# A change to a kernel

A Trainium2 kernel in raw Bass. Each change is traced through the code before it is run; then its result is given, and at the end why.

## The inputs

From the reference program:

~~~python
kernel_name = 'mk_macaron_d1_jaxref_r8_110c62'
~~~

The reference program's inputs, by name, type and shape:

~~~text
L0_attn_hidden_states: float32 [1, 2048, 128]
L0_attn_Wq: float32 [128, 128]
L0_attn_Wk: float32 [128, 128]
L0_attn_Wv: float32 [128, 128]
L0_attn_Wg: float32 [128, 128]
L0_attn_Wo: float32 [128, 128]
L0_attn_sk_w1: float32 [128, 16]
L0_attn_sk_w2: float32 [16, 256]
L0_attn_sk_b2: float32 [256]
L0_attn_sv_w1: float32 [128, 16]
L0_attn_sv_w2: float32 [16, 256]
L0_attn_sv_b2: float32 [256]
L0_attn_gnorm_w: float32 [32]
L0_ffn_shared_gate: float32 [256, 128]
L0_ffn_shared_up: float32 [256, 128]
L0_ffn_shared_down: float32 [128, 256]
L0_ffn_gate_w: float32 [8, 128, 256]
L0_ffn_up_w: float32 [8, 128, 256]
L0_ffn_down_w: float32 [8, 256, 128]
L0_ffn_router_w: float32 [8, 128]
L0_ffn_routing_bias: float32 [8]
~~~

## The kernel

This version passes the check below. Parts that the changes do not touch are left out, as marked.

~~~python
from contextlib import ExitStack
import numpy as np
import concourse.bass as bass
from concourse import mybir
ALU = mybir.AluOpType
ACT = mybir.ActivationFunctionType
F32 = mybir.dt.float32
F16 = mybir.dt.float16
BF16 = mybir.dt.bfloat16
U32 = mybir.dt.uint32
AX_X = mybir.AxisListType.X
P = 128
T = 2048
D = 128
NC = T // P
GT = 4
NG = NC // GT
GW = GT * P
ER = 8
E = ER + 1
I = 256
IH = I // P
EW = 3 * I
H = 4
DK = D // H
M = 64
LOW = 16
HM = H * M
EPS = 1e-5
CLAMP = 32.0
SLOT_ROWS = 6 * LOW + 2
STACK = 3 * DK
STACK_AT = H * STACK + 2 * DK
XS = 64.0
# ... lines 35 to 41 stand in the diff
LAST = [max(s for s in range(SPF) if FIRST[s][1] == g) for g in range(NG)]
PREP = [IH * LAST[0] + 6, IH * LAST[0] + 16, IH * LAST[2] + 6]
RING = 4
BY_POOL = 2
C_ID = 0
C_TRI = C_ID + P
C_REST = C_TRI + P
C_LOW = C_REST + P
C_PART = C_LOW + 1
C_HEAD = C_PART + 1
C_IOTA = C_HEAD + H
# ... lines 53 to 58 stand in the diff
    angle = np.arange(T, dtype=np.float32)[:, None] * inv.astype(np.float32)[None, :]
    row = np.arange(P)
    out = np.zeros((P, C_END), np.float32)
    out[:, C_ID:C_ID + P] = np.eye(P)
    out[:, C_TRI:C_TRI + P] = row[:, None] <= row[None, :]
    out[:, C_REST:C_REST + P] = row[:, None] > row[None, :]
    out[:, C_LOW] = (row // (2 * LOW) == 1) | (row == 6 * LOW + 1)
    out[:, C_PART] = 1 - 2 * out[:, C_LOW]
    out[:, C_HEAD:C_HEAD + H] = row[:, None] // DK == np.arange(H)[None, :]
# ... lines 68 to 72 left out
def macaron_kernel(nc, x_in, consts, w_ffn, w_router, router_bias, w_qkvg, w_low, w_slots, w_out, gnorm, out):
    x_d = x_in.rearrange("(g c p) d -> g p c d", p=P, c=GT)
    out_d = out.rearrange("(g c p) d -> g p c d", p=P, c=GT)
    with ExitStack() as ctx:
# ... lines 77 to 91 left out
        wlow = sb("wlow", [P, 2 * LOW])
        wqkvg_hi = sb("wqkvg_hi", [P, 4 * D], F16)
        wqkvg_lo = sb("wqkvg_lo", [P, 4 * D], F16)
        wlow_hi = sb("wlow_hi", [P, 3, 2 * LOW], F16)
        wlow_lo = sb("wlow_lo", [P, 3, 2 * LOW], F16)
# ... lines 97 to 99 left out
        zero16 = sb("zero16", [P, HM + 4 * DK], F16)
# ... lines 101 to 104 left out
        stats = sb("stats", [P, NG, GT, 6])
        mv = sb("mv", [P, NG, GT, 2])
        rstd = sb("rstd", [P, NG, GT])
        shift = sb("shift", [P, NG, GT])
        zeros = sb("zeros", [P, GT])
        xn = sb("xn", [P, 2, GT, D])
# ... lines 111 to 122 left out
        gate_s = sb("gate_s", [P, IH, GW])
        h32 = sb("h32", [P, RING, GW])
        h_hi = sb("h_hi", [P, NG, IH, GW], F16)
        h_lo = sb("h_lo", [P, NG, IH, GW], F16)
# ... lines 127 to 138 left out
        state_raw = sb("state_raw", [P, HM + 4 * DK])
        blocks = sb("blocks", [P, HM + 4 * DK])
        state = sb("state", [P, 2, HM + 2 * 2 * DK])
# ... lines 142 to 158 left out
        o_var = sb("o_var", [P, H])
        o_rstd = sb("o_rstd", [P, H])
        var_e = sb("var_e", [P, NC])
        power = sb("power", [P, NC])
        o2 = sb("o2", [P, D])
        o3 = sb("o3", [P, D])
# ... lines 165 to 174 stand in the diff
        qk_t_ps = qk_ps[:, :].bitcast(F16)
        logit_ps, o_ps = s_ps[:, 0:HM], c_ps[:, 0:P]
        vslot_t_ps, proj_ps = vturn_ps[:, 0:HM], vturn_ps[:, HM:2 * HM]
        o_t_ps, y_ps, p_t_ps = oturn_ps[:, 0:P], oturn_ps[:, P:2 * P], oturn_ps[:, HM:2 * HM]
        def stacked(q_block, k_block):
            at, step = q_block * DK, STACK_AT + (k_block - q_block) * DK
            return qk_parts[:, at:at + 2 * step].rearrange("p (a r) -> p a r", a=2)[:, :, 0:H * STACK].rearrange(
                "p a (h r) -> p a h r", h=H)[:, :, :, 0:DK]
        ident, tri, rest = cst[:, C_ID:C_ID + P], cst[:, C_TRI:C_TRI + P], cst[:, C_REST:C_REST + P]
        x_loaded = [sem(f"x_loaded{g}") for g in range(NG)]
        ident_loaded, consts_loaded = sem("ident_loaded"), sem("consts_loaded")
# ... lines 186 to 194 left out
        xn_last_done, xn_pool_done = sem("xn_last_done"), sem("xn_pool_done")
        xt_turned, xt_hi_done, xt_lo_done = sem("xt_turned"), sem("xt_hi_done"), sem("xt_lo_done")
        router_done, z_done, score_done, route_step = sem("router_done"), sem("z_done"), sem("score_done"), sem("route_step")
        gate_done, up_done, silu_done, hmul_done = sem("gate_done"), sem("up_done"), sem("silu_done"), sem("hmul_done")
        hhi_done, hlo_done, down_done, added = sem("hhi_done"), sem("hlo_done"), sem("down_done"), sem("added")
        ones_set, shared_set, power_set = sem("ones_set"), sem("shared_set"), sem("power_set")
        whi0_done, wr_hi_done, wlo0_done = sem("whi0_done"), sem("wr_hi_done"), sem("wlo0_done")
        names = ("low_turned low_hi_done low_lo_done v_projected v_copied g_projected gate_silu gate_ready "
                 "projected slots_done clip_done slots_exp rope_parts qk_done "
# ... lines 204 to 209 left out
        S = {n: sem(n) for n in names.split()}
        block = ctx.enter_context(nc.Block())
        @block.sync
        def _(sp):
            sp.dma_start(x[:, 0:GT, :], x_d[0]).then_inc(x_loaded[0], 16)
            sp.dma_start(cst[:, 0:C_TRI], consts[:, 0:C_TRI]).then_inc(ident_loaded, 16)
            for g in range(1, NG):
                sp.dma_start(x[:, g * GT:(g + 1) * GT, :], x_d[g]).then_inc(x_loaded[g], 16)
# ... lines 218 to 221 left out
            sp.dma_start(cst[:, C_TRI:C_END], consts[:, C_TRI:C_END]).then_inc(consts_loaded, 16)
# ... lines 223 to 226 left out
            for b in range(3):
                sp.dma_start(wslots[b * 2 * LOW:(b + 1) * 2 * LOW, :], w_slots[0:2 * LOW, :]).then_inc(attn_loaded, 16)
            for b in range(2):
                sp.dma_start(wslots[6 * LOW + b:6 * LOW + b + 1, :], w_slots[2 * LOW:2 * LOW + 1, :]).then_inc(attn_loaded, 16)
# ... lines 231 to 233 left out
            for g in range(NG):
                sp.wait_ge(added, 2 * (SPF + SPF - NG + g + 1))
                sp.dma_start(out_d[g], x[:, g * GT:(g + 1) * GT, :]).then_inc(out_written, 16)
            sp.wait_ge(out_written, 16 * NG)
        @block.scalar
        def _(act):
# ... lines 240 to 245 left out
                act.activation(w_hi[:, 0, :], wf[:, 0, :], ACT.Copy, scale=WS).then_inc(whi0_done, 1)
            def split_expert(e):
                act.wait_ge(experts_loaded[e], 16)
                act.activation(w_hi[:, e, :], wf[:, e % WF, :], ACT.Copy, scale=WS).then_inc(ehi_done, 1)
            def apply(k, g, first=0, end=None):
# ... lines 251 to 257 stand in the diff
                if end is None or end == last:
                    i.then_inc(xn_done, 1)
            def high(k, g):
                act.wait_ge(xt_turned, NG * k + g + 1)
                if k == 1:
                    act.wait_ge(up_done, IH * (LAST[g] + 1))
# ... lines 264 to 266 left out
                act.activation(xt_hi[:, g * GW:(g + 1) * GW], xt_ps[k][g][:, :], ACT.Copy,
                               scale=XS).then_inc(xt_hi_done, 1)
            def gate_half(s, ih):
                u = IH * s + ih
                if not (isinstance(s, int) and s == 0):
                    act.wait_ge(hmul_done, u - 1)
# ... lines 273 to 275 left out
            def high_half(s, slot, ih):
                u = IH * s + ih
                act.wait_ge(hmul_done, u + 1)
                if not (isinstance(s, int) and s < NG):
                    act.wait_ge(down_done, 2 * (s - NG) + 2)
                act.activation(h_hi[:, slot, ih, :], h32[:, (IH * slot + ih) % RING, :], ACT.Copy).then_inc(hhi_done, 1)
# ... lines 282 to 284 left out
            def scores(f):
                act.wait_ge(z_done, f + 1)
                act.activation(score[:, :, :], score_z[:, :, :], ACT.Sigmoid).then_inc(score_done, 1)
                act.preload_act_table(ACT.Silu)
            def low_copy(g):
                act.wait_ge(S["low_turned"], g + 1)
                if g == 0:
                    act.wait_ge(ones_set, 3)
                act.activation(low_st[0:6 * LOW, g * GW:(g + 1) * GW], low_ps[g], ACT.Copy,
                               scale=1.0 / (XS * WS)).then_inc(S["low_hi_done"], 1)
            def value_copy(g):
                act.wait_ge(S["v_projected"], g + 1)
                act.activation(v_all[:, g * GT:(g + 1) * GT, :], v_ps[g][:, :].rearrange("p (c d) -> p c d", d=D), ACT.Copy,
                               scale=1.0 / (XS * WS)).then_inc(S["v_copied"], 1)
            def gate_silu(g):
                act.wait_ge(S["g_projected"], g + 1)
                act.activation(gate_raw[:, g * GT:(g + 1) * GT, :], g_ps[g][:, :].rearrange("p (c d) -> p c d", d=D), ACT.Silu,
                               scale=1.0 / (XS * WS)).then_inc(S["gate_silu"], 1)
            def first_ffn():
                split_shared()
                apply(0, 0)
                high(0, 0)
                apply(0, 1)
# ... lines 308 to 310 left out
                apply(0, 2)
# ... lines 312 to 315 left out
                apply(0, 3)
# ... lines 317 to 321 left out
                for u in range(2 * IH, IH * SPF):
                    half(u // IH, u // IH % NG, u % IH)
                    if u % 4 == 0 and 4 <= u <= 4 * (E - 1):
                        split_expert(u // 4)
                    if u == 7:
                        scores(0)
                    for g in range(NG - 1):
                        if u == PREP[g] + 3:
                            apply(1, g, 0, 2)
                        elif u == PREP[g] + 4:
                            apply(1, g, 2, GT)
                        elif u == PREP[g] + 6:
                            high(1, g)
                        elif u == PREP[g] + 9:
                            low_copy(g)
                        elif u == PREP[g] + 10:
                            value_copy(g)
                        elif u == PREP[g] + 12:
                            gate_silu(g)
            def second_ffn():
                with act.Fori(1, E) as e:
                    for g in range(NG):
                        for ih in range(IH):
                            half(SPF + NG * e + g, g, ih)
            def slots_exponent(c, p, n):
                act.wait_ge(S["clip_done"], c + 1)
                if n >= 2:
                    act.wait_ge(S["back_done"], c - 1)
                    act.wait_ge(S["sums_added"], c - 1)
                act.activation(slots[:, p, :], clipped[:, p, :], ACT.Exp, scale=1.0 / WS).then_inc(S["slots_exp"], 1)
            def qk_high(c, p, n):
                act.wait_ge(S["qk_done"], c + 1)
                if n >= 1:
                    act.wait_ge(S["qk_turned"], c)
                act.activation(stacked(0, 0), qk[:, p, :].rearrange("p (a h d) -> p a h d", a=2, h=H), ACT.Copy)
                act.activation(stacked(1, 2), qk[:, p, :].rearrange("p (a h d) -> p a h d", a=2, h=H), ACT.Copy).then_inc(S["qk_hi_done"], 1)
            def copy_qk_parts(c, p, n):
                act.wait_ge(S["qk_turned"], c + 1)
                if n >= 2:
                    act.wait_ge(S["s_done"], c - 1)
                act.activation(qk_t[0:STACK, p, :, :], qk_t_ps[0:STACK, :].rearrange("p (a t) -> p a t", a=2 * H), ACT.Copy).then_inc(S["qk_t_copied"], 1)
            def copy_q(c, p, n):
                act.wait_ge(S["qk_turned"], c + 1)
                act.activation(q_t[:, p, :], q_t_ps, ACT.Copy).then_inc(S["q_t_copied"], 1)
# ... lines 366 to 375 left out
            def copy_value_slots(c, p, n):
                act.wait_ge(S["vslot_turned"], c + 1)
                act.wait_ge(S["v_summed"], c + 1)
                if n >= 2:
                    act.wait_ge(S["a_done"], c - 1)
                for j in range(2):
                    rows = slice(j * M, (j + 1) * M)
                    i = act.activation(vslot_t[rows, p, :, j, :], vslot_t_ps[rows, :].rearrange("p (a b) -> p a b", a=2), ACT.Copy)
                i.then_inc(S["vslot_copied"], 1)
            def copy_state(c, p, n):
                if n >= 1:
# ... lines 387 to 389 left out
                    act.activation(state_raw[:, :], state_ps[:, 0:HM + 4 * DK], ACT.Copy).then_inc(S["raw_copied"], 1)
# ... lines 391 to 409 left out
            def attn_step(i, n):
                front, mid, last, end = stages(i, n)
# ... lines 412 to 415 left out
                if front:
                    qk_high(*front)
                if front:
                    copy_state(*front)
                if front:
                    slots_exponent(*front)
                if end:
                    copy_o(*end)
                if front:
                    copy_qk_parts(*front)
                if front:
                    copy_value_slots(*front)
                if mid:
                    soft_exp(*mid)
                if last:
                    o_square(*last)
                if front:
                    copy_q(*front)
# ... lines 434 to 445 stand in the diff
            apply(2, 0)
            copy_o(*out14)
            high(2, 0)
            o_square(*fifteen)
            apply(2, 1)
# ... lines 451 to 454 left out
            apply(2, 2)
            half(SPF + 1, 1, 0)
            high(2, 2)
            apply(2, 3)
# ... lines 459 to 463 left out
            scores(1)
# ... lines 465 to 468 left out
        def _(pool):
# ... lines 470 to 485 left out
            def apply(g):
                pool.wait_ge(shift_done, g + 1)
                if g >= 2:
                    pool.wait_ge(xt_turned, g - 1)
                for c in range(GT - BY_POOL, GT):
                    i = nc.gpsimd.tensor_scalar(xn[:, g % 2, c, :], x[:, g * GT + c, :], rstd[:, g, c:c + 1], shift[:, g, c:c + 1],
                                                ALU.mult, ALU.add)
                i.then_inc(xn_pool_done, 1)
            def rest_of(s, slot, ih):
                pool.wait_ge(hhi_done, IH * s + ih + 1)
                nc.gpsimd.tensor_tensor(h_lo[:, slot, ih, :], h32[:, (IH * slot + ih) % RING, :], h_hi[:, slot, ih, :],
# ... lines 497 to 503 left out
            def route_weights(f):
                pool.wait_ge(route_step, 8 * f + 7)
                if f:
                    pool.wait_ge(added, 2 * SPF)
# ... lines 508 to 513 left out
            def scale_low(scaled):
                pool.wait_ge(attn_loaded, 16 * 9)
                nc.gpsimd.tensor_scalar(scaled, wlow[:, :].unsqueeze(1).broadcast_to([P, 3, 2 * LOW]), WS, None,
# ... lines 517 to 530 left out
            def slots_part():
                pool.wait_ge(whi_done, 3)
                pool.wait_ge(consts_loaded, 16)
# ... lines 534 to 540 left out
            def constants_of_attention():
                nc.gpsimd.memset(low_st[6 * LOW:P, :], 1.0).then_inc(ones_set, 1)
                pool.wait_ge(ones_set, 1)
# ... lines 544 to 547 left out
                for h in range(H):
                    i = nc.gpsimd.memset(blocks[h * DK:(h + 1) * DK, h * M:(h + 1) * M], 1.0)
                i.then_inc(S["blocks_set"], 1)
                pool.wait_ge(S["blocks_set"], 2)
                for j in range(2):
                    half = slice(j * M, (j + 1) * M)
                    i = nc.gpsimd.memset(blocks[half, HM:].rearrange("p (a b d) -> p a b d", a=2, d=DK)[:, :, j, :], 1.0)
                i.then_inc(S["blocks_set"], 1)
                pool.wait_ge(S["blocks_set"], 3)
                nc.gpsimd.memset(ones32[:, :], 1.0).then_inc(ones_set, 1)
            def ident_half():
                pool.wait_ge(ident_loaded, 16)
                nc.gpsimd.tensor_copy(ident16[:, :], ident).then_inc(ones_set, 1)
            def gates_of(g):
                pool.wait_ge(S["gate_silu"], g + 1)
                for c in range(g * GT, (g + 1) * GT):
                    i = nc.gpsimd.tensor_tensor(gates[:, c, :], gate_raw[:, c, :], gn[:, :], ALU.mult)
                i.then_inc(S["gate_ready"], 1)
            def first_ffn():
                low3 = wsc[:, 0:6 * LOW].rearrange("p (b r) -> p b r", b=3)
                constants_of_attention()
                tokens(0, 0, 2)
                apply(1)
                tokens(0, 2, 3)
                rest_of(0, 0, 0)
                apply(2)
                tokens(0, 3, NG)
                rest_of(0, 0, 1)
                apply(3)
                for u in range(2, IH * SPF):
                    rest_of(u // IH, u // IH % NG, u % IH)
                    if u == 3:
                        ident_half()
                    elif u == 12:
                        route_weigh(0)
                        route_weights(0)
                    elif u == 15:
                        scale_low(low3)
                    elif u == 16:
                        split_high(wlow_hi[:, :, :], low3, 0)
                    elif u == 17:
                        split_low(wlow_lo[:, :, :], low3, wlow_hi[:, :, :], 0)
                    elif u == 19:
                        scale_qkvg(wsc[:, :])
                    elif u == 21:
                        split_high(wqkvg_hi[:, :], wsc[:, :], 1)
                    elif u == 23:
                        split_low(wqkvg_lo[:, :], wsc[:, :], wqkvg_hi[:, :], 1)
                    elif u == 25:
                        scale_slots()
                    elif u == 27:
                        split_high(wslots_hi[rows, :], wsc[rows, :], 2)
                    elif u == 29:
                        slots_part()
                    elif u == 31:
                        slots_low()
                    elif u == 33:
                        slots_stack()
                    for g in range(NG - 1):
                        if u == PREP[g] + 1:
                            tokens(1, g, g + 1)
                        elif u == PREP[g] + 14:
                            gates_of(g)
            def second_ffn():
                for s in range(SPF, SPF + 2 * NG):
                    for ih in range(IH):
# ... lines 614 to 617 left out
                with pool.Fori(2, E) as e:
                    for g in range(NG):
                        for ih in range(IH):
                            rest_of(SPF + NG * e + g, g, ih)
            def rope_add(c, p, n):
                half = DK // 2
                dst = rope_s[:, :].rearrange("p (a b j) -> p a b j", b=2, j=half)
                pool.wait_ge(S["rope_parts"], c + 1)
                if n >= 2:
                    pool.wait_ge(S["back_done"], c - 1)
                tc_ = rope_c[:, :].rearrange("p (a b j) -> p a b j", b=2, j=half)
                to = qk[:, p, :].rearrange("p (a b j) -> p a b j", b=2, j=half)
                nc.gpsimd.tensor_tensor(to[:, :, 0, :], tc_[:, :, 0, :], dst[:, :, 0, :], ALU.subtract)
                nc.gpsimd.tensor_tensor(to[:, :, 1, :], tc_[:, :, 1, :], dst[:, :, 1, :], ALU.add).then_inc(S["qk_done"], 1)
# ... lines 632 to 637 left out
            def qk_low(c, p, n):
                pool.wait_ge(S["qk_hi_done"], c + 1)
                pool.wait_ge(S["qk_done"], c + 1)
                nc.gpsimd.tensor_tensor(stacked(2, 1), qk[:, p, :].rearrange("p (a h d) -> p a h d", a=2, h=H),
                                        stacked(0, 0), ALU.subtract).then_inc(S["qk_lo_done"], 1)
# ... lines 643 to 647 left out
            def attn_step(i, n):
                front, mid, last, end = stages(i, n)
                if front:
                    rope_add(*front)
                if end:
                    root_o(*end)
                if front:
                    qk_low(*front)
                if front:
                    mask_state(*front)
                if last:
                    gate_o(*last)
            def before():
                tokens(2, 0, 1)
            nc.gpsimd.memset(zeros[:, :], 0.0)
            nc.gpsimd.memset(power[:, :], -0.5).then_inc(power_set, 1)
# ... lines 664 to 669 stand in the diff
            attention(pool, attn_step, before)
            fifteen, out14, out15 = stages(NC + 1, NC + 1)[2], stages(NC + 1, NC + 1)[3], stages(NC + 2, NC + 2)[3]
            root_o(*out14)
            tokens(2, 1, 2)
            gate_o(*fifteen)
            root_o(*out15)
# ... lines 676 to 678 left out
        def _(dve):
# ... lines 680 to 688 left out
            def spread(f, g, first, end):
                if f == 0:
                    dve.wait_ge(x_loaded[g], 16)
                elif f == 1:
                    dve.wait_ge(added, 2 * (LAST[g] + 1))
                else:
                    dve.wait_ge(S["y_added"], GT * (g + 1))
                for c in range(first, end):
                    i = nc.vector.bn_stats(stats[:, g, c, :], x[:, g * GT + c, :])
                if end == GT:
                    i.then_inc(stats_done, 1)
            def gather(f, g):
                m = NG * f + g
                dve.wait_ge(stats_done, m + 1)
                for c in range(GT):
                    i = nc.vector.bn_aggr(mv[:, g, c, :], stats[:, g, c, :])
                i.then_inc(mv_done, 1)
            def moments(f, g):
                spread(f, g, 0, GT)
                gather(f, g)
            def apply(f, g):
# ... lines 710 to 716 stand in the diff
            def low_part(f, g):
                dve.wait_ge(xt_hi_done, NG * f + g + 1)
                nc.vector.scalar_tensor_tensor(xt_lo[:, g * GW:(g + 1) * GW], xt_ps[f][g][:, :], XS,
                                               xt_hi[:, g * GW:(g + 1) * GW], ALU.mult,
                                               ALU.subtract).then_inc(xt_lo_done, 1)
            def route_z(f):
# ... lines 723 to 752 left out
            def route_pick(f):
                routed(f, 5)
                if f == 0:
                    dve.wait_ge(consts_loaded, 16)
# ... lines 757 to 760 left out
            def add_half(s, e, g, j):
                dve.wait_ge(down_done, 2 * s + j + 1)
                for c in range(2 * j, 2 * j + 2):
                    t = g * GT + c
# ... lines 765 to 767 left out
                i.then_inc(added, 1)
            def hidden(s, slot, ih):
                u = IH * s + ih
# ... lines 771 to 774 left out
                nc.vector.scalar_tensor_tensor(h32[:, (IH * slot + ih) % RING, :], up_ps[ih][:, :], HS / (XS * WS), gate_s[:, ih, :],
                                               ALU.mult, ALU.mult).then_inc(hmul_done, 1)
            def low_rest(g):
                dve.wait_ge(S["low_hi_done"], g + 1)
                rows = slice(4 * LOW, 6 * LOW)
                nc.vector.scalar_tensor_tensor(low_st[rows, g * GW:(g + 1) * GW], low_ps[g][rows, :], 1.0 / (XS * WS),
                                               low_st[rows, g * GW:(g + 1) * GW], ALU.mult,
                                               ALU.subtract).then_inc(S["low_lo_done"], 1)
            def first_ffn():
                moments(0, 0)
                moments(0, 1)
                apply(0, 0)
# ... lines 787 to 798 left out
                for u in range(2 * IH, IH * SPF):
                    s, ih = u // IH, u % IH
# ... lines 801 to 806 left out
                    elif u == 8:
                        route_best(0)
                    elif u == 9:
                        route_which(0, 0, 6)
                    elif u == 10:
                        route_which(0, 6, 11)
                    elif u == 11:
# ... lines 814 to 820 left out
                    elif u == 8:
                        split_expert(2)
                    for g in range(NG - 1):
                        if u == PREP[g]:
                            spread(1, g, 0, 2)
                        elif u == PREP[g] + 1:
                            spread(1, g, 2, GT)
                            gather(1, g)
                        elif u == PREP[g] + 7:
                            low_part(1, g)
                        elif u == PREP[g] + 10:
# ... lines 832 to 835 left out
            def second_step(s, e, g, e2):
                for ih in range(IH):
# ... lines 838 to 855 left out
            def rope_multiply(c, p, n):
                if n >= 1:
                    dve.wait_ge(S["qk_done"], c)
                dve.wait_ge(S["projected"], c + 1)
                half = DK // 2
                src = proj_ps.rearrange("p (a b j) -> p a b j", b=2, j=half)
                dst = rope_s[:, :].rearrange("p (a b j) -> p a b j", b=2, j=half)
                cos = cst[:, bass.ds(C_COS + c * half, half)]
                sin = cst[:, bass.ds(C_SIN + c * half, half)]
                nc.vector.tensor_tensor(rope_c[:, :].rearrange("p (a j) -> p a j", j=half),
                                        proj_ps.rearrange("p (a j) -> p a j", j=half),
                                        cos.unsqueeze(1).broadcast_to([P, 4 * H, half]), ALU.mult)
                nc.vector.tensor_tensor(dst[:, :, 0, :], src[:, :, 1, :],
                                        sin.unsqueeze(1).broadcast_to([P, 2 * H, half]), ALU.mult)
                nc.vector.tensor_tensor(dst[:, :, 1, :], src[:, :, 0, :],
                                        sin.unsqueeze(1).broadcast_to([P, 2 * H, half]), ALU.mult).then_inc(S["rope_parts"], 1)
            def clip_slots(c, p, n):
                dve.wait_ge(S["slots_done"], c + 1)
                if n >= 2:
                    dve.wait_ge(S["slots_exp"], c - 1)
                nc.vector.tensor_scalar(clipped[:, p, :], slots_ps[:, :], CLAMP * WS, -CLAMP * WS, ALU.min,
                                        ALU.max).then_inc(S["clip_done"], 1)
            def mask_s(c, p, n):
                dve.wait_ge(S["s_done"], c + 1)
                if n >= 2:
                    dve.wait_ge(S["logits_done"], c - 1)
                nc.vector.tensor_tensor(s_masked[:, p, :, :], s_ps[:, :].rearrange("p (h t) -> p h t", h=H),
                                        tri.unsqueeze(1).broadcast_to([P, H, P]), ALU.mult).then_inc(S["s_mask_done"], 1)
            def value_sums(c, p, n):
                dve.wait_ge(S["vslot_turned"], c + 1)
                if n >= 2:
                    dve.wait_ge(S["sums_prod"], c - 1)
                if n >= 1:
                    dve.wait_ge(S["v_summed"], c)
                for a in range(2):
                    i = nc.vector.tensor_tensor_scan(v_sums[:, p, a, :], ones32[:, :], vslot_t_ps[:, a * P:(a + 1) * P],
                                                     v_sums[:, 1 - p, a, P - 1:P], ALU.mult, ALU.add)
                i.then_inc(S["v_summed"], 1)
# ... lines 894 to 904 left out
            def soft_scale(c, p, n):
# ... lines 906 to 909 left out
                nc.vector.scalar_tensor_tensor(logit[:, :], logit_ps, DK ** -0.5, slot_inv[:, p, 0:HM], ALU.mult,
# ... lines 911 to 930 left out
            def mask_a(c, p, n):
# ... lines 932 to 934 left out
                nc.vector.tensor_tensor(a_masked[:, :, :], c_ps[:, :].rearrange("p (h t) -> p h t", h=H),
                                        tri.unsqueeze(1).broadcast_to([P, H, P]), ALU.mult).then_inc(S["a_mask_done"], 1)
            def norm_shares(c, p, n):
# ... lines 938 to 942 left out
                nc.vector.tensor_tensor(o1[:, :].rearrange("p (h d) -> p h d", h=H), o_ps.rearrange("p (h d) -> p h d", h=H),
                                        prob_inv[:, p, :].unsqueeze(2).broadcast_to([P, H, DK]), ALU.mult).then_inc(S["o1_done"], 1)
# ... lines 945 to 947 left out
            def norm_variance(c, p, n):
# ... lines 949 to 951 left out
                nc.vector.tensor_scalar(o_var[:, :], o_ss[:, :], DK * EPS, None, ALU.add).then_inc(S["o_var_done"], 1)
            def norm_apply(c, p, n):
# ... lines 954 to 957 left out
                nc.vector.scalar_tensor_tensor(o3[:, :].rearrange("p (h d) -> p h d", h=H), o2[:, :].rearrange("p (h d) -> p h d", h=H),
                                               DK ** 0.5, o_rstd[:, :].unsqueeze(2).broadcast_to([P, H, DK]), ALU.mult,
# ... lines 960 to 963 left out
            def attn_step(i, n):
                front, mid, last, end = stages(i, n)
                if front:
                    rope_multiply(*front)
                if end:
                    norm_squares(*end)
                if last:
                    prob_total(*last)
                if last:
                    prob_scale(*last)
                if end:
                    norm_variance(*end)
                if front:
                    clip_slots(*front)
                if last:
                    prob_invert(*last)
# ... lines 980 to 985 left out
                if last:
                    mask_a(*last)
                if mid:
                    soft_scale(*mid)
                if front:
                    value_sums(*front)
# ... lines 992 to 995 left out
                if last:
                    norm_shares(*last)
                if front:
                    mask_s(*front)
            def before():
                moments(2, 0)
# ... lines 1002 to 1010 stand in the diff
            prob_total(*fifteen)
            prob_scale(*fifteen)
            norm_variance(*out14)
            prob_invert(*fifteen)
            apply(2, 0)
# ... lines 1016 to 1024 left out
            apply(2, 1)
# ... lines 1026 to 1030 left out
            apply(2, 2)
            hidden(SPF, 0, 1)
            hidden(SPF + 1, 1, 0)
            apply(2, 3)
# ... lines 1035 to 1048 left out
            second_ffn()
        @block.tensor
        def _(pe):
            mm = nc.tensor.matmul
            def turn(k, g):
                n = NG * k + g
# ... lines 1055 to 1062 stand in the diff
                elif k == 2 and g == 3:
                    pe.wait_ge(S["y_added"], NC)
                elif k:
# ... lines 1066 to 1073 stand in the diff
                    i = nc.tensor.transpose(xt_ps[k][g][:, c * P:(c + 1) * P], xn[:, g % 2, c, :], ident)
                i.then_inc(xt_turned, 1)
            def router(f, g):
                pe.wait_ge(wr_split, 1)
                if g == 0:
                    pe.wait_ge(xt_lo_done, NG * 2 * f + 3)
                pe.wait_ge(xt_lo_done, NG * 2 * f + g + 1)
                for c in range(g * GT, (g + 1) * GT):
                    ts = slice(c * P, (c + 1) * P)
                    dst = router_ps[f][:, c * ER:(c + 1) * ER]
                    mm(dst, xt_hi[:, ts], wr_hi[:, :], start=True, stop=False)
                    mm(dst, xt_hi[:, ts], wr_lo[:, :], start=False, stop=False)
                    i = mm(dst, xt_lo[:, ts], wr_hi[:, :], start=False, stop=True)
# ... lines 1087 to 1089 left out
            def down_half(s, slot, e, j):
                pe.wait_ge(hlo_done, 2 * s + 2)
                if not (isinstance(s, int) and s == 0):
                    pe.wait_ge(added, 2 * (s - 1) + j + 1)
                if isinstance(s, int) and s == SPF:
                    pe.wait_ge(S["o1_done" if j else "logit_scaled"], NC)
                for c in range(2 * j, 2 * j + 2):
                    dst = down_ps[j][:, c % 2 * P:(c % 2 + 1) * P]
                    k = 0
                    for ih in range(IH):
                        at = 2 * I + ih * D
                        for hp, wp in ((h_hi, w_hi), (h_hi, w_lo), (h_lo, w_hi)):
                            i = mm(dst, hp[:, slot, ih, c * P:(c + 1) * P], wcols(wp, e, at, D),
                                   start=(k == 0), stop=(k == 3 * IH - 1))
                            k += 1
                i.then_inc(down_done, 1)
            def unit(s, e, g, ih, xt=None):
                u = IH * s + ih
                if not (isinstance(s, int) and s == 0):
                    pe.wait_ge(hmul_done, u - 1)
# ... lines 1110 to 1112 left out
                for at, ps, done in ((ih * P, gate_ps[ih], gate_done), (I + ih * P, up_ps[ih], up_done)):
                    mm(ps[:, :], wcols(w_hi, e, at, P), xt_hi[:, ts], start=True, stop=False)
                    if isinstance(s, int) and s == 0 and ih == 0:
                        pe.wait_ge(wlo0_done, 1)
                    mm(ps[:, :], wcols(w_lo, e, at, P), xt_hi[:, ts], start=False, stop=False)
                    if xt is not None:
                        pe.wait_ge(xt_lo_done, xt)
                    mm(ps[:, :], wcols(w_hi, e, at, P), xt_lo[:, ts], start=False, stop=True).then_inc(done, 1)
            def first_ffn():
                turn(0, 0)
                pe.wait_ge(whi0_done, 1)
                for u in range(IH * SPF):
                    s, ih = u // IH, u % IH
# ... lines 1126 to 1136 left out
                    for n in range(NG - 1):
                        if u == PREP[n] + 5:
                            turn(1, n)
                        elif u == PREP[n] + 8:
                            low_project(n)
                        elif u == PREP[n] + 9:
                            value_project(n)
                        elif u == PREP[n] + 11:
# ... lines 1145 to 1148 left out
            def second_ffn():
                with pe.Fori(1, E) as e:
                    for g in range(NG):
                        s = SPF + NG * e + g
                        for ih in range(IH):
# ... lines 1154 to 1158 left out
            def keep_busy(ps, count):
                for _ in range(count):
                    mm(ps[:, 0:HM + 4 * DK], zero16[:, 0:P], zero16[:, :], start=True, stop=True)
            def three(dst, a, b, signal):
                mm(dst, a[0], b[0], start=True, stop=False)
                mm(dst, a[0], b[1], start=False, stop=False)
                mm(dst, a[1], b[0], start=False, stop=True).then_inc(signal, 1)
            def low_project(g):
                ts = slice(g * GW, (g + 1) * GW)
# ... lines 1168 to 1177 stand in the diff
                    ts = slice((g * GT + c) * P, (g * GT + c + 1) * P)
                    dst, ws = ps[:, c * D:(c + 1) * D], slice(at, at + D)
                    mm(dst, xt_hi[:, ts], wqkvg_hi[:, ws], start=True, stop=False)
                    mm(dst, xt_hi[:, ts], wqkvg_lo[:, ws], start=False, stop=False)
# ... lines 1182 to 1200 stand in the diff
                if n >= 1:
                    pe.wait_ge(S["clip_done"], c)
# ... lines 1203 to 1209 stand in the diff
                pe.wait_ge(S["qk_lo_done"], c + 1)
                pe.wait_ge(S["clip_done"], c + 1)
                if n >= 1:
                    pe.wait_ge(S["qk_t_copied"], c)
                nc.tensor.transpose(q_t_ps, qk[:, p, 0:D], ident)
                for a in range(2):
                    for h in range(H):
                        at = a * STACK_AT + h * STACK
                        i = nc.tensor.transpose(qk_t_ps[0:STACK, (a * H + h) * P:(a * H + h + 1) * P], qk_parts[:, at:at + STACK], ident16[:, :])
                i.then_inc(S["qk_turned"], 1)
            def scores(c, p, n):
                pe.wait_ge(S["qk_t_copied"], c + 1)
# ... lines 1222 to 1228 stand in the diff
            def turn_v(c, p, n):
                pe.wait_ge(S["slots_exp"], c + 1)
                pe.wait_ge(S["rope_parts"], c + 1)
                for a in range(2):
                    i = nc.tensor.transpose(vslot_t_ps[:, a * P:(a + 1) * P], slots[:, p, HM + a * P:HM + (a + 1) * P], ident)
                i.then_inc(S["vslot_turned"], 1)
# ... lines 1235 to 1241 stand in the diff
                if n >= 1:
                    pe.wait_ge(S["state_copied"], c)
                    pe.wait_ge(S["q_t_copied"], c + 1)
                    mm(logit_ps, q_t[:, p, :], state[:, p, 0:HM], start=True, stop=False, skip_group_check=True)
            def logits_of_chunk(c, p, n):
                pe.wait_ge(S["s_mask_done"], c + 1)
                for h in range(H):
                    hs = slice(h * M, (h + 1) * M)
                    i = mm(logit_ps[:, hs], s_masked[:, p, h, :], slots[:, p, hs], start=(n == 0), stop=True, skip_group_check=True)
                i.then_inc(S["logits_done"], 1)
            def add_sums(c, p, n):
                pe.wait_ge(S["sums_prod"], c + 1)
                mm(ksum_ps, rest, slots[:, p, 0:HM], start=False, stop=True, skip_group_check=True).then_inc(S["sums_added"], 1)
            def add_state(c, p, n):
                if n >= 1:
                    pe.wait_ge(S["raw_copied"], c)
                mm(state_ps[:, 0:HM], qk[:, p, D:2 * D], slots[:, p, 0:HM], start=False, stop=True, skip_group_check=True)
                for a in range(2):
                    i = mm(state_ps[:, HM + a * 2 * DK:HM + (a + 1) * 2 * DK], slots[:, p, HM + a * P:HM + (a + 1) * P],
                           v_all[:, c, a * 2 * DK:(a + 1) * 2 * DK], start=False, stop=True, skip_group_check=True)
                i.then_inc(S["back_done"], 1)
            def turn_p(c, p, n):
# ... lines 1264 to 1269 stand in the diff
                    i = nc.tensor.transpose(p_t_ps[:, a * P:(a + 1) * P], prob[:, a * P:(a + 1) * P], ident)
                i.then_inc(S["p_turned"], 1)
            def weights_a(c, p, n):
                pe.wait_ge(S["p_scaled"], c + 1)
# ... lines 1274 to 1279 stand in the diff
                i.then_inc(S["a_done"], 1)
            def outputs(c, p, n):
                pe.wait_ge(S["a_mask_done"], c + 1)
                for h in range(H):
                    hs = slice(h * DK, (h + 1) * DK)
                    if n >= 1 and h % 2 == 0:
                        pair = slice(h * DK, (h + 2) * DK)
                        mm(o_ps[:, pair], p_t[:, p, h // 2, :], state[:, p, HM + h * DK:HM + (h + 2) * DK],
                           start=True, stop=True, skip_group_check=True)
                    i = mm(o_ps[:, hs], a_masked[:, h, :], v_all[:, c, hs], start=(n == 0), stop=True, skip_group_check=True)
# ... lines 1290 to 1297 left out
            def out_proj(c, p, n):
                pe.wait_ge(S["o_copied"], c + 1)
                mm(y_ps, o_t[:, :], wo[:, :], start=True, stop=True).then_inc(S["y_done"], 1)
            def attn_step(i, n):
                front, mid, last, end = stages(i, n)
                if front:
                    project(*front)
                if mid:
                    running_sums(*mid)
                if last:
                    turn_p(*last)
                if mid:
                    add_state(*mid)
                if front:
                    slot_logits(*front)
                keep_busy(c_ps, BUSY.get((n, "slot_logits"), 0))
                if mid:
                    logits_of_earlier(*mid)
                if mid:
                    logits_of_chunk(*mid)
                keep_busy(c_ps, BUSY.get((n, "logits_of_chunk"), 0))
                if last:
                    weights_a(*last)
                if mid:
                    add_sums(*mid)
                keep_busy(c_ps, BUSY.get((n, "add_sums"), 0))
                if end:
                    turn_o(*end)
                if front:
                    turn_v(*front)
                keep_busy(c_ps, BUSY.get((n, "turn_v"), 0))
                if front:
                    turn_qk(*front)
                keep_busy(c_ps, BUSY.get((n, "turn_qk"), 0))
                if end:
                    out_proj(*end)
                if last:
                    outputs(*last)
                if front:
                    scores(*front)
                keep_busy(c_ps, BUSY.get((n, "scores"), 0))
            pe.wait_ge(zeros_set, 1)
# ... lines 1340 to 1356 stand in the diff
            weights_a(*fifteen)
            turn(2, 0)
            turn_o(*out14)
            out_proj(*out14)
            outputs(*fifteen)
# ... lines 1362 to 1373 left out
            unit(SPF + 2, 0, 2, 1)
            down_half(SPF + 1, 1, 0, 0)
            for g in range(NG):
                router(1, g)
            unit(SPF + 3, 0, 3, 0, NG * 2 + 4)
# ... lines 1379 to 1390 stand in the diff
        step(2 * k + 1, 5)
    if before:
        before()
    step(NC, NC)
def kernel(**inputs):
# ... lines 1396 to 1403 left out
    down = down.reshape(E, IH, P, D).transpose(0, 2, 1, 3).reshape(E, P, IH * D)
    slots = _np.zeros((P, 2 * HM), _np.float32)
    slots[0:LOW, 0:HM] = a["attn_sk_w2"]
    slots[LOW:2 * LOW, HM:] = a["attn_sv_w2"]
    slots[2 * LOW, 0:HM] = a["attn_sk_b2"]
    slots[2 * LOW, HM:] = a["attn_sv_b2"]
# ... lines 1410 to 1428 left out
~~~

## The check

Each version is built for the chip and then run in the instruction-level simulator with its race detector on. The run must end, and the outputs must be finite and agree with the reference within bounds. A version can fail by a data race, a semaphore race, a deadlock, NaN or inf, wrong values, a read of memory that it has not written, or a refusal by the build. The simulator fills memory that was never written with NaN and refuses most reads of bytes that still belong to an earlier tile.

## Change 1, to the kernel above

~~~diff
--- before.py
+++ after.py
@@ -35,7 +35,6 @@
 WS = 64.0
 HS = 16.0
 WF = 3
-BY_DVE = (2, 0, 2)
 SPF = NG * E
 FIRST = ([(0, g) for g in range(NG)] + [(e, g) for e in range(1, E) for g in (0, 1)]
          + [(e, 2) for e in range(1, E)] + [(e, 3) for e in range(1, E)])
@@ -53,6 +52,8 @@
 C_COS = C_IOTA + ER
 C_SIN = C_COS + NC * DK // 2
 C_END = C_SIN + NC * DK // 2
+def by_vector(f, g):
+    return 2 if f == 2 or (f, g) in ((0, 0), (1, NG - 1)) else 0
 def constants():
     half = DK // 2
     inv = np.float32(1.0) / np.float32(10000.0) ** (np.arange(half, dtype=np.float32) / np.float32(half))
@@ -165,10 +166,10 @@
         o_t = sb("o_t", [P, P])
         bank = [ctx.enter_context(nc.psum_tensor(f"bank{b}", [P, 512], F32)) for b in range(8)]
         gate_ps, up_ps, down_ps = [bank[0], bank[1]], [bank[2], bank[3]], [bank[4], bank[5]]
-        xt_ps = [bank[6:8] * 2, [bank[6]] * 4, [bank[6]] * 3 + [bank[7]]]
+        xt_ps = [bank[6:8] * 2, [bank[6]] * 3 + [bank[5]], [bank[6]] * 3 + [bank[7]]]
         router_ps = [bank[6][:, 0:NC * ER], bank[6][:, 0:NC * ER]]
-        low_ps = [b[0:6 * LOW, :] for b in [bank[7]] * 3 + [bank[1]]]
-        v_ps, g_ps = [bank[6]] * 3 + [bank[3]], [bank[7]] * 3 + [bank[5]]
+        low_ps = [b[0:6 * LOW, :] for b in [bank[7]] * 4]
+        v_ps, g_ps = [bank[6]] * 3 + [bank[1]], [bank[7]] * 3 + [bank[5]]
         state_ps, sum_ps, qk_ps, slots_ps, s_ps, c_ps, vturn_ps, oturn_ps = bank
         q_t_ps = slots_ps[:, 0:P]
         ksum_ps = sum_ps[:, 0:HM]
@@ -251,7 +252,7 @@
                 act.wait_ge(shift_done, NG * k + g + 1)
                 if NG * k + g >= 2:
                     act.wait_ge(xt_turned, NG * k + g - 1)
-                last = GT - BY_DVE[k] if k or g == 0 else GT - BY_POOL
+                last = GT - by_vector(k, g) if k or g == 0 else GT - BY_POOL
                 for c in range(first, last if end is None else end):
                     i = act.activation(xn[:, g % 2, c, :], x[:, g * GT + c, :], ACT.Identity,
                                        bias=shift[:, g, c:c + 1], scale=rstd[:, g, c:c + 1])
@@ -434,12 +435,18 @@
             act.preload_act_table(ACT.Silu)
             first_ffn()
             gate_silu(2)
+            zero = stages(0, 0)[0]
+            qk_high(*zero)
             apply(1, 3)
+            copy_qk_parts(*zero)
             high(1, 3)
+            copy_q(*zero)
             low_copy(3)
             value_copy(3)
             gate_silu(3)
             act.preload_act_table_set("natural_log_exp_and_others")
+            slots_exponent(*zero)
+            copy_value_slots(*zero)
             attention(act, attn_step)
             act.preload_act_table(ACT.Silu)
             fifteen, out14, out15 = stages(NC + 1, NC + 1)[2], stages(NC + 1, NC + 1)[3], stages(NC + 2, NC + 2)[3]
@@ -664,6 +671,9 @@
             pool.wait_ge(power_set, 1)
             first_ffn()
             tokens(1, 3, NG)
+            zero = stages(0, 0)[0]
+            rope_add(*zero)
+            qk_low(*zero)
             gates_of(2)
             gates_of(3)
             pool.wait_ge(S["gate_ready"], NG)
@@ -710,7 +720,7 @@
                 dve.wait_ge(rstd_done, NG * f + g + 1)
                 if NG * f + g >= 2:
                     dve.wait_ge(xt_turned, NG * f + g - 1)
-                for c in range(GT - BY_DVE[f], GT):
+                for c in range(GT - by_vector(f, g), GT):
                     i = nc.vector.tensor_scalar(xn[:, g % 2, c, :], x[:, g * GT + c, :], mv[:, g, c, 0:1], rstd[:, g, c:c + 1],
                                                 ALU.subtract, ALU.mult)
                 i.then_inc(xn_last_done, 1)
@@ -1002,9 +1012,15 @@
             nc.vector.memset(zero16[:, :], 0.0).then_inc(zeros_set, 1)
             nc.vector.memset(wts[:, :, 0:1], 0.5 / (WS * HS)).then_inc(shared_set, 1)
             first_ffn()
+            zero = stages(0, 0)[0]
             moments(1, 3)
+            rope_multiply(*zero)
+            clip_slots(*zero)
+            apply(1, 3)
             low_part(1, 3)
+            mask_s(*zero)
             low_rest(3)
+            value_sums(*zero)
             attention(dve, attn_step, before)
             fifteen, out14, out15 = stages(NC + 1, NC + 1)[2], stages(NC + 1, NC + 1)[3], stages(NC + 2, NC + 2)[3]
             norm_squares(*out14)
@@ -1055,8 +1071,8 @@
                 pe.wait_ge(xn_done, n + 1)
                 if k == 0 and g:
                     pe.wait_ge(xn_pool_done, g)
-                elif k != 1:
-                    pe.wait_ge(xn_last_done, g + 2 if k else 1)
+                elif by_vector(k, g):
+                    pe.wait_ge(xn_last_done, g + 3 if k == 2 else k + 1)
                 if k == 2 and g == 0:
                     pe.wait_ge(S["v_summed"], NC)
                     pe.wait_ge(S["vslot_copied"], NC)
@@ -1066,8 +1082,10 @@
                     pe.wait_ge(xt_lo_done, n)
                     if g == 0:
                         pe.wait_ge(z_done, 1)
+                    elif g < 3:
+                        pe.wait_ge(S["v_copied"], g)
                     else:
-                        pe.wait_ge(S["v_copied"], g)
+                        pe.wait_ge(added, 2 * SPF)
                 elif g >= 2:
                     pe.wait_ge(xt_lo_done, n - 1)
                 for c in range(GT):
@@ -1168,10 +1186,8 @@
                 pe.wait_ge(xt_lo_done, NG + g + 1)
                 if g == 0:
                     pe.wait_ge(wlo_done, 2)
-                elif g < 3:
+                else:
                     pe.wait_ge(S["gate_silu"], g)
-                else:
-                    pe.wait_ge(hmul_done, IH * SPF)
                 three(low_ps[g], (wlow_hi[:, :, :], wlow_lo[:, :, :]), (xt_hi[:, ts], xt_lo[:, ts]), S["low_turned"])
             def token_project(g, ps, at, done):
                 for c in range(GT):
@@ -1182,19 +1198,19 @@
                     i = mm(dst, xt_lo[:, ts], wqkvg_hi[:, ws], start=False, stop=True)
                 i.then_inc(done, 1)
             def value_project(g):
+                if g == 3:
+                    pe.wait_ge(hmul_done, IH * SPF)
                 token_project(g, v_ps[g], 2 * D, S["v_projected"])
             def gate_project(g):
                 if g < 3:
                     pe.wait_ge(S["low_lo_done"], g + 1)
-                else:
-                    pe.wait_ge(added, 2 * SPF)
                 token_project(g, g_ps[g], 3 * D, S["g_projected"])
             def project(c, p, n):
                 if n >= 1:
                     pe.wait_ge(S["v_summed"], c)
                     pe.wait_ge(S["vslot_copied"], c)
                 else:
-                    pe.wait_ge(S["v_copied"], NG)
+                    pe.wait_ge(S["v_copied"], NG - 1)
                 three(proj_ps, (xt_hi[:, bass.ds(c * P, P)], xt_lo[:, bass.ds(c * P, P)]),
                       (wqkvg_hi[:, 0:2 * D], wqkvg_lo[:, 0:2 * D]), S["projected"])
             def slot_logits(c, p, n):
@@ -1203,7 +1219,8 @@
                     pe.wait_ge(S["q_t_copied"], c)
                 else:
                     pe.wait_ge(wlo_done, 3)
-                    pe.wait_ge(S["low_lo_done"], NG)
+                    pe.wait_ge(S["low_lo_done"], 1)
+                    pe.wait_ge(hmul_done, IH * SPF)
                 mm(slots_ps[:, :], low_st[0:SLOT_ROWS, bass.ds(c * P, P)], wslots_st[0:SLOT_ROWS, :], start=True,
                    stop=True).then_inc(S["slots_done"], 1)
             def turn_qk(c, p, n):
@@ -1222,7 +1239,7 @@
                 if n >= 1:
                     pe.wait_ge(S["logit_scaled"], c)
                 else:
-                    pe.wait_ge(S["gate_silu"], NG)
+                    pe.wait_ge(added, 2 * SPF)
                 for h in range(H):
                     i = mm(s_ps[:, h * P:(h + 1) * P], qk_t[0:STACK, p, H + h, :], qk_t[0:STACK, p, h, :], start=True, stop=True)
                 i.then_inc(S["s_done"], 1)
@@ -1235,7 +1252,7 @@
             def running_sums(c, p, n):
                 pe.wait_ge(S["slots_exp"], c + 1)
                 if n == 0:
-                    pe.wait_ge(S["low_lo_done"], NG)
+                    pe.wait_ge(S["v_copied"], NG)
                 mm(ksum_ps, tri, slots[:, p, 0:HM], start=(n == 0), stop=True, skip_group_check=True).then_inc(S["sums_done"], 1)
             def logits_of_earlier(c, p, n):
                 pe.wait_ge(S["s_mask_done"], c + 1)
@@ -1264,6 +1281,8 @@
                 pe.wait_ge(S["prob_done"], c + 1)
                 if n >= 1:
                     pe.wait_ge(S["p_scaled"], c)
+                else:
+                    pe.wait_ge(S["low_lo_done"], NG)
                 if n >= 2:
                     pe.wait_ge(S["y_added"], c - 1)
                 for a in range(2):
@@ -1274,6 +1293,8 @@
                 pe.wait_ge(S["vslot_copied"], c + 1)
                 if n >= 1:
                     pe.wait_ge(S["o1_done"], c)
+                else:
+                    pe.wait_ge(S["gate_silu"], NG)
                 for a in range(2):
                     for j in range(2):
                         i = mm(c_ps[:, (2 * a + j) * P:(2 * a + j + 1) * P], vslot_t[:, p, a, j, :], p_t[:, p, a, :], start=True, stop=True)
@@ -1340,17 +1361,24 @@
             keep_busy(bank[0], 20)
             pe.wait_ge(ident_loaded, 16)
             first_ffn()
-            keep_busy(bank[0], 16)
+            pe.wait_ge(hmul_done, IH * SPF)
+            mm(state_ps[:, 0:HM + 4 * DK], zero16[:, 0:P], zero16[:, :], start=True, stop=True, skip_group_check=True)
+            pe.wait_ge(consts_loaded, 16)
+            pe.wait_ge(ones_set, 3)
+            zero = stages(0, 0)[0]
+            project(*zero)
+            slot_logits(*zero)
+            keep_busy(qk_ps, 12)
+            turn_qk(*zero)
+            keep_busy(sum_ps, 4)
             turn(1, 3)
-            keep_busy(bank[0], 4)
+            scores(*zero)
+            keep_busy(sum_ps, 4)
             low_project(3)
             value_project(3)
             gate_project(3)
-            pe.wait_ge(consts_loaded, 16)
-            pe.wait_ge(ones_set, 3)
-            pe.wait_ge(S["low_lo_done"], NG)
-            pe.wait_ge(S["gate_silu"], NG)
-            mm(state_ps[:, 0:HM + 4 * DK], zero16[:, 0:P], zero16[:, :], start=True, stop=True, skip_group_check=True)
+            keep_busy(c_ps, 6)
+            turn_v(*zero)
             attention(pe, attn_step)
             fifteen, out14, out15 = stages(NC + 1, NC + 1)[2], stages(NC + 1, NC + 1)[3], stages(NC + 2, NC + 2)[3]
             turn_p(*fifteen)
@@ -1379,12 +1407,12 @@
             down_half(SPF + 1, 1, 0, 1)
             unit(SPF + 3, 0, 3, 1)
             second_ffn()
-BUSY = {(0, "scores"): 4, (0, "slot_logits"): 14, (0, "turn_qk"): 6, (0, "turn_v"): 5, (1, "add_sums"): 5, (1, "logits_of_chunk"): 5, (1, "slot_logits"): 6, (1, "turn_qk"): 5}
+BUSY = {(1, "add_sums"): 5, (1, "logits_of_chunk"): 5, (1, "slot_logits"): 6, (1, "turn_qk"): 5}
 def stages(i, n):
     return [(i - late, (n - late) % 2, n - late) if 0 <= n - late < NC else None
             for late in range(4)]
 def attention(eng, step, before=None):
-    for i in range(4):
+    for i in range(1, 4):
         step(i, i)
     with eng.Fori(2, NC // 2) as k:
         step(2 * k, 4)
~~~

### Trace

1. Hunks in order.
 - `BY_DVE` becomes `by_vector(f, g)`: 2 for f=2, (0,0) and (1,3), else 0.
 - `xt_ps[1][3]` moves from bank 6 to bank 5, `low_ps[3]` from bank 1 to bank 7, and `v_ps[3]` from bank 3 to bank 1. `g_ps[3]` stays in bank 5.
 - ACT: `last` uses `by_vector`, and chunk 0's front work is interleaved with group 3's preparation.
 - Pool: `rope_add` and `qk_low` of chunk 0 come before `gates_of(2)`.
 - DVE: `apply` uses `by_vector`. Chunk 0's rope, clip, mask and value sums are interleaved, and `apply(1, 3)` is new.
 - PE `turn`: new thresholds on `xn_last_done`, and `added` instead of `v_copied` for g=3.
 - PE projections: waits move among `low_project`, `value_project`, `gate_project`, `project`, `slot_logits`, `scores`, `running_sums`, `turn_p` and `weights_a`.
 - PE main sequence: chunk 0 is peeled, with fillers on `qk_ps`, `sum_ps` and `c_ps`.
 - `BUSY` loses its n=0 entries, and `attention` starts at step 1.

2. Bank names. `state_ps, sum_ps, qk_ps, slots_ps, s_ps, c_ps, vturn_ps, oturn_ps = bank` gives banks 0 to 7 in that order. So `state_ps` is `gate_ps[0]`, `sum_ps` is `gate_ps[1]`, `qk_ps`/`slots_ps` are `up_ps`, and `s_ps`/`c_ps` are `down_ps`. Bank 6 holds the value turns and `proj_ps`; bank 7 holds the output turns.

3. `xn_last_done` counts. DVE increments for (0,0), (1,3), then (2,0) to (2,3), giving 1, 2, 3 to 6. `turn` waits 1 at (0,0), `k + 1` = 2 at (1,3), and `g + 3` = 3 to 6 at k=2. At (1,3) ACT covers c=0,1 (`last` = 2) and DVE covers c=2,3. For (1,0) to (1,2) `last` is 4, and `apply(1, g, 2, GT)` increments. Counts agree.

4. Does `turn(1, 3)` write bank 5 too soon? It waits `added` 2*SPF = 72, so all the reads of `down_ps[1]` are over. The xn slot is g%2 = 1, and both appliers wait `xt_turned` 6, the turn of group 1. That closes it.

5. First peeled PE work. `hmul_done` 72 frees banks 0 to 3 from the gate and up readers. The zero matmul to bank 0 is safe. `project` writes bank 6 columns 256:512 after `v_copied` 3, meaning group 2's copy out of bank 6 is done. `slot_logits` writes bank 3 from group 0's columns of `low_st`, for which `low_lo_done` 1 suffices. `keep_busy(qk_ps, 12)` writes bank 2, free, and `turn_qk` overwrites it afterwards.

6. Could the interleaving deadlock? DVE runs `moments(1,3)`, then rope for chunk 0 on `projected`. Pool runs the tokens for group 3, then `rope_add`. ACT's `qk_high` needs `qk_done` 1, and its `apply(1,3)` needs `shift_done` 8, already supplied by Pool. PE's `turn_qk` needs `qk_lo_done` and `clip_done`; ACT reaches `copy_qk_parts` after it. PE's `turn(1,3)` needs `xn_done` 8 and DVE's `apply(1,3)`, both of which stand before anything that waits for this turn. No cycle appears.

7. Is any step 0 call lost? PE: project, slot_logits, turn_v, turn_qk, scores are all called. The printed DVE front calls rope_multiply, clip_slots, value_sums and mask_s are all present. ACT's `copy_state` is guarded by `if n >= 1`. Pool's `mask_state` is dropped and its body is left out; `state_copied` is awaited as c from n=1, which fits a function inactive at n=0.

8. `scores(*zero)` writes bank 4 after `added` 72 and `qk_t_copied` 1. Both `keep_busy(sum_ps, 4)` calls write bank 1 while nobody reads it; the later `value_project(3)` result in bank 1 is protected by `running_sums` waiting `v_copied` 4.

9. `low_project(3)` writes bank 7 after `gate_silu` 3, so `g_ps[2]` has been read. It also waits `xt_lo_done` 8. That DVE pass waits `xt_hi_done` 8, so both readers of bank 5's transposes have finished before `gate_project(3)` writes bank 5. Removing the `added` wait there is covered by `turn(1, 3)`.

10. What protects the result of `gate_project(3)`? It writes `g_ps[3]` = bank 5, all 512 columns, and increments `g_projected` to 4. ACT reads it in `gate_silu(3)`: `act.wait_ge(S["g_projected"], 4)`, then a Silu of `g_ps[3]`. The next PE line is `keep_busy(c_ps, 6)`. `c_ps` is also bank 5. Its body is `mm(ps[:, 0:HM + 4 * DK], zero16..., start=True, stop=True)`, with HM + 4*DK = 256 + 128 = 384 columns, and it contains no wait.

11. Can an earlier PE wait cover that read? The read cannot begin before `g_projected` reaches 4, which is the last increment in front of the fillers, so no wait already passed can cover it. The first later wait is in `turn_v`, on `slots_exp` 1, which ACT issues after `gate_silu(3)`; it stands behind the six filler matmuls. The new `gate_silu` NG wait in `weights_a` is later still. Nothing orders the six zero writes against ACT's read of the same partitions and columns.

12. Timing. ACT still has `low_copy(3)` and `value_copy(3)` in front of its read, while PE goes directly on, so the fillers very likely start before or during the read. The Trainium skill's PSUM page says that a TensorE write and a ScalarE read on one bank and quadrant at once collide, and that the hardware does not arbitrate. With no overlap in time, the read would find zeros for three of group 3's four chunks.

13. Remaining fillers. `BUSY` at n=1 uses `c_ps` after `turn_v(*zero)` has waited `slots_exp` 1, which ACT's strict FIFO queue places after `gate_silu(3)`. Those are covered. `turn_p` on bank 7 waits `low_lo_done` 4, also covered.

14. Weighing. The counters and the peeled order hold. The fault is `keep_busy(c_ps, 6)` overwriting the live gate projection in bank 5, unordered on every schedule. Wrong gates would follow, but the race detector should meet the unordered write and read first. The forecast is a data race.

Verdict before the run: it fails with a data race (chance of passing: 4 in 100).

### Result

The version failed with a data race.

~~~text
PsumBankConflict: PSUM bank conflict (core 0): Activation READ(bank5) and the earlier PE WRITE(bank5) both use PSUM bank 5, partitions 0-31, and nothing orders them: the earlier instruction is PE instruction #1548 and engine Activation is only synchronized with PE instructions through #1542.
Prior Instruction I-4976 :  PE Matmult out=[dt.float32@bank5_set:[[512, 128], [1, 384]]] in=[dt.float16@zero16_set:[[384, 128], [1, 384]], dt.float16@zero16_set:[[384, 128], [1, 128]]] start_tensor_calc=True stop_tensor_calc=True tile_size=(128, 128) tile_position=(0, 0) 
Current Instruction I-634 : ACT Activation wait:S[g_projected]>=4 out=[dt.float32@gate_raw_set+1536:[[2048, 128], [1, 512]]] in=[dt.float32@bank5_set:[[512, 128], [1, 512]], 0, 0.000244140625, 0] func=ActivationFunctionType.Silu  update:S[gate_silu]++1
~~~

## Trying a fix

Steps 10 to 12 found it: PE write I-4976, 384 columns of bank 5, is a filler of `keep_busy(c_ps, 6)`, and Activation I-634 is the `gate_silu(3)` read, synchronized only through #1542, before #1548. The fillers need a free bank; `qk_ps` is free since `scores(*zero)` waited `qk_t_copied` 1.

~~~diff
--- before.py
+++ after.py
@@ -1378,5 +1378,5 @@
             value_project(3)
             gate_project(3)
-            keep_busy(c_ps, 6)
+            keep_busy(qk_ps, 6)
             turn_v(*zero)
             attention(pe, attn_step)
~~~

Bank 2's only reader since `turn_qk(*zero)` is `copy_qk_parts`, counted before the fillers; its next reader waits for `qk_turned` 2, which follows them. Bank 5 then stays untouched until `turn_v` has waited `slots_exp` 1, behind `gate_silu(3)` in ACT's queue. No count or space changes. The remaining risk is a second fault among the peeled calls, or in left-out lines, that the early stop hid; the printed waits show none. Chance of passing: 86 in 100.

The patched version passed the check.

The pass confirms that with `keep_busy(qk_ps, 6)` the reported conflict is gone and that no second fault shows in this check; the patched version was not run on a chip. The patch cures the fault. It adds no wait and keeps all six fillers and the peeled chunk 0. "Stays untouched" holds for PE writes only: `gate_silu(3)` still reads bank 5 in that span.

## Why change 1 failed

The deciding rule is the one in the message: two engines' accesses to one PSUM bank and quadrant that nothing orders are a bank conflict; the Trainium skill's PSUM page says of the chip that a TensorE write and a ScalarE read on one bank and quadrant at once raise a collision, and colliding reads mostly return wrong data. Before the change the `c_ps` fillers ran inside `attention`, after `pe.wait_ge(S["gate_silu"], NG)`, which the change removed from the main sequence. A chip could be harmed too, depending on timing; not run.

The trace in hindsight. The forecast was right, by the cause reported. Steps 10 and 11 decided it and hold: the alias of `c_ps`, and no wait between the last `g_projected` increment and the fillers. Step 12 says that without overlap in time the read would find zeros; that is so only where the fillers come first, and a read that ends before they start gets the right values. The counts in steps 3 to 5 hold: 72 for both `IH * SPF` and `2 * SPF`, and 2 for `xn_last_done` at group 3. Step 7 rested on the left-out body of `mask_state`, and step 6 on Pool lines that are partly left out. The pass of the patched version, which keeps the peeled steps, settles for the simulator the doubts about deadlock, `state_copied` and the moved banks.

To carry over. When filler matmuls are placed next to a moved PSUM result, resolve the filler's name to its bank and find a PE wait, before the fillers, on the last reader of whatever that bank holds or on something ordered after that reader.
